# A change to a kernel

A Trainium2 kernel in raw Bass. Each change is traced through the code before it is run; then its result is given, and at the end why.

## The inputs

From the reference program:

~~~python
kernel_name = 'mk_adaln_ffn_d2_seqx_r4_1f9117'
~~~

The reference program's inputs, by name, type and shape:

~~~text
x: float32 [4, 512, 512]
fside_BxSxS_0: float32 [4, 512, 512]
cond_512: float32 [4, 128]
L0_cond_w: float32 [512]
L0_cond_u: float32 [512]
L0_ffn_gate_up_packed: int32 [2816, 64]
L0_ffn_gate_up_scales: float16 [4, 2816]
L0_ffn_down_packed: int32 [512, 176]
L0_ffn_down_scales: float16 [11, 512]
L1_cond_w: float32 [512]
L1_cond_u: float32 [512]
L1_ffn_ln_gamma: float32 [512]
L1_ffn_ln_beta: float32 [512]
L1_ffn_spline_bases: float32 [64, 8, 16]
L1_ffn_spline_slopes: float32 [64, 8, 16]
L1_ffn_output_scale: float32 [64]
~~~

## The kernel

This version passes the check below. Parts that the changes do not touch are left out, as marked.

~~~python
from contextlib import ExitStack
import concourse.bass as bass
import numpy as np
from concourse import mybir
B, T, C = 4, 512, 512
P = 128
CT = C // P
TC = T // P
NCH = B * TC
INNER = 1408
PAIRS = INNER // P
TD = 128
TILES, SLICE, GRID = 64, 8, 16
CLUSTERS = TILES // 8
FULL = 2
REST = PAIRS - 4 * FULL
BIG = float(2.0 ** 126)
SEED = float(0x7EF311C3)
E30 = float(np.exp(np.float64(30.0)))
SELECT_AT = 2
UNPACK = (2, 2, 1, 1, 1, 1, 1, 1, 1, 1, 0)
GATHER_AT = 3
N_POOL = 11
PLACES0 = (0, 2, 3, 4, 6, 8, 9, 10, 11, 12, 14)
PLACES = (-1, 2, 4, 5, 7, 8, 10, 11, 12, 13)
ROUND = float(2 ** 23)
SEED_E = 0.0506
def reciprocal_factors():
    cheb = np.polynomial.chebyshev.Chebyshev([0, 0, 0, 0, 0, 1]).convert(kind=np.polynomial.Polynomial)
    top = float(cheb(1 / SEED_E))
    num = np.array([1.0 if i == 0 else 0.0 for i in range(6)]) - cheb.coef / top / SEED_E ** np.arange(6)
    quot, _ = np.polynomial.polynomial.polydiv(num, np.array([1.0, -1.0]))
    roots = np.polynomial.polynomial.polyroots(quot)
    roots = [r for r in roots if r.imag > 0]
    lead = np.sqrt(quot[4])
    return [(float(np.sqrt(lead)), float(-np.sqrt(lead) * r.real), float(lead * r.imag ** 2)) for r in roots]
def build_program(nc, xT, kT, x, cond, w0, w1, u0, u1, gu_pack, gu_scale, dn_pack, dn_scale,
# ... lines 38 to 40 left out
    ALU, ACT, AX = mybir.AluOpType, mybir.ActivationFunctionType, mybir.AxisListType.X
# ... lines 42 to 52 left out
    with ctx:
        def sb(name, shape, dt):
            return ctx.enter_context(nc.sbuf_tensor(name, shape, dt))
        def sem(name):
            return ctx.enter_context(nc.semaphore(name))
# ... lines 58 to 70 left out
        E = sb("E", [P, T], f32)
        vs = sb("vs", [P, 2, T], f32)
        ekv = sb("ekv", [P, T], f32)
        EU = sb("EU", [P, 2, T], f32)
        F = sb("F", [P, 2, 2, T], f32)
        G = sb("G", [P, 2, 2, T], f32)
# ... lines 77 to 94 left out
        decay = sb("decay", [P, 2, CT, B], f32)
        kappa = sb("kappa", [P, 2, CT, B], f32)
# ... lines 97 to 103 left out
        stat = sb("stat", [P, 9, TC], f32)
        shq = sb("shq", [P, 3], i32)
        junk = sb("junk", [P, 2, C], bf16)
# ... lines 107 to 116 left out
        DN = (FULL + REST) * C
        gp_i = z_i[:, 0:2 * INNER]
        dp_i = z_i[:, 2 * INNER:2 * INNER + DN]
        PIECE, GP, NBUF = 1024, 4 * INNER, 3
# ... lines 121 to 131 left out
        KNOTS = SLICE * GRID
# ... lines 133 to 135 left out
        tab_rest = EU[:, :, :].rearrange("p a b -> p (a b)")[0:TILES, 0:2 * KNOTS]
        tab_part = ekv[:, :].bitcast(bf16)[0:TILES, 0:6 * KNOTS].rearrange("p (a b) -> p a b", a=3)
        looked = xTb[:, :, :].rearrange("p a b -> p (a b)")
        looked_s = F[:, :, :, :].rearrange("p a b c -> p (a b c)")
        gi = E[:, 0:NCH * SLICE].rearrange("p (c j) -> p c j", j=SLICE)
        gt = E[:, NCH * SLICE:2 * NCH * SLICE].rearrange("p (c j) -> p c j", j=SLICE)
        bs = E[:, 2 * NCH * SLICE:4 * NCH * SLICE].rearrange("p (i n) -> p i n", i=2)
        knot_hot = kbuf[:, :, :].rearrange("p a b -> p (a b)").bitcast(bf16)[:, 0:NCH * KNOTS]
        ps = ctx.enter_context(nc.psum_tensor("ps", [P, 8, 512], f32))
        Y0, TR0 = 4, 6
        names = ("side_loaded_0 side_loaded_1 first_rows_loaded channels_loaded rows_loaded "
                 "gate_up_codes_loaded down_codes_loaded gate_up_scales_loaded down_scales_loaded "
                 "decay_inputs_loaded late_inputs_loaded spline_tables_loaded out_stored numbers_made "
                 "half_set scales_high scales_low weights_high weights_low cond_summed cond_tanh_ready "
                 "decay_scale_ready rate_exp_ready mixing_scales_ready shifts_set words_shifted "
                 "words_packed code_placed sign_carried value_masked slopes_summed slope_signs_ready "
                 "slope_diagonal_ready slope_signs_spread slope_signs_copied ranks_ready ranges_started "
                 "identity_ready side_capped exp_ready value_scaled exp_value_ready own_exp_ready "
                 "own_exp_scaled edge_set forward_scanned backward_scanned own_value_ready "
# ... lines 155 to 167 left out
        SSQ, RS, SUM, NMEAN, VAR, RSTD, VAREPS, SSQEPS, NBIAS = range(9)
        def rev(ap):
            return ap[:, ::-1]
# ... lines 171 to 189 left out
        def value(i):
            return code[i % NBUF][:, 0:unpack[i][1] * unpack[i][2]].bitcast(f16).rearrange("p (m n) -> p m n", m=unpack[i][1])
        def factor(i, scales):
            _, nt, n, (_, _, cols), _, _ = unpack[i]
            if i >= PAIRS + 4:
                return scales[:, cols].rearrange("p (m n) -> p m n", m=nt)
            return scales[:, cols].unsqueeze(1).broadcast_to([P, nt, n])
        def unpack_with(j):
            return list(range(5, PAIRS + 6))[sum(UNPACK[:j]):sum(UNPACK[:j + 1])]
        places = [PLACES0] + [PLACES] * (B - 2) + [()]
        def mixing(b, i):
            if i not in places[b]:
                return None, None, None
            start = 7 if b == 0 else 8 * (b + 1)
            end = 8 * (b + 2)
            k = start + places[b].index(i)
            return (k if k < end else None, k - 1 if (b == 0 or k > start) and k <= end else None,
                    k - 2 if b == 0 or k > start + 1 else None)
        def splits(b, i):
            if i < PAIRS or b == B - 1:
                return []
            ready = {m: max(PAIRS, places[b][steps.index((b + 1, m, 0)) - (7 if b == 0 else 8 * (b + 1)) + 2])
                     for m in range(CT)}
            return [m for m in range(CT) if ready[m] == i]
        by_pool = list(range(N_POOL))
        by_dve = list(range(N_POOL, NCH))
        by_act = [c for c in by_pool if c % 4 > 0]
        def chosen_bank(b):
            half_bank = ps[0:TILES, (4, 4, 5, 0)[b], :].bitcast(bf16)
            return half_bank[:, (b == 1) * TC * P:((b == 1) + 1) * TC * P]
        def table_bank(i):
            return (6, 7, 4, 5, 6, 7, 1, 2)[i]
        block = ctx.enter_context(nc.Block())
        @block.sync
        def _(sp):
            def load_k(n):
                b, m, _ = steps[first_of[n]]
                if n >= 2:
                    sp.wait_ge(s["own_exp_ready"], last_of[n - 2] + 1)
                    sp.wait_ge(s["value_scaled"], n - 1)
                    sp.wait_ge(s["side_capped"], n - 1)
                sp.dma_start(kbuf[:, n % 2, :], kT[m, :, b, :]).then_inc(s["side_loaded_%d" % (n % 2)], 16)
            def load_x(b):
                if b > 0:
                    sp.wait_ge(s["input_low"], 4 * b)
                sp.dma_start(xTb[:, :, :], xT[:, :, b, :].rearrange("m p t -> p m t")).then_inc(s["channels_loaded"], 16)
            load_k(0)
            for l, (wv, uv) in enumerate(((w0, u0), (w1, u1))):
                sp.dma_start(wl[:, l, :], wv).then_inc(s["decay_inputs_loaded"], 16)
                sp.dma_start(ul[:, l, :], uv).then_inc(s["decay_inputs_loaded"], 16)
            sp.dma_start(Tg[:, 1, :], cond.rearrange("(o b) t -> o (b t)", o=1).broadcast_to([P, B * TD])).then_inc(s["decay_inputs_loaded"], 16)
            sp.dma_start(gp_i, gu_pack).then_inc(s["gate_up_codes_loaded"], 16)
            sp.dma_start(gs_h, gu_scale).then_inc(s["gate_up_scales_loaded"], 16)
            load_k(1)
            load_x(0)
            sp.dma_start(dp_i, dn_pack).then_inc(s["down_codes_loaded"], 16)
            sp.dma_start(ds_h, dn_scale).then_inc(s["down_scales_loaded"], 16)
            sp.dma_start(Tg[0:TILES, 0, 0:SLICE * GRID], slopes.rearrange("t j g -> t (j g)")).then_inc(s["late_inputs_loaded"], 16)
            sp.dma_start(gam[:, :], gamma.rearrange("(o n) -> o n", o=1).broadcast_to([P, C])).then_inc(s["late_inputs_loaded"], 16)
            sp.dma_start(bet[:, :], beta.rearrange("(o n) -> o n", o=1).broadcast_to([P, C])).then_inc(s["late_inputs_loaded"], 16)
            sp.dma_start(z[:, 0:TC, :], x[0].rearrange("(c p) n -> p c n", p=P)).then_inc(s["first_rows_loaded"], 16)
            for n in range(2, 10):
                load_k(n)
            load_x(1)
            for n in range(10, 12):
                load_k(n)
            sp.wait_ge(s["weights_low"], PAIRS + 6)
            sp.wait_ge(s["weights_high"], PAIRS + 6)
            for b in range(1, B):
                sp.dma_start(z[:, TC * b:TC * (b + 1), :],
                             x[b].rearrange("(c p) n -> p c n", p=P)).then_inc(s["rows_loaded"], 16)
            for n in range(12, 14):
                load_k(n)
            load_x(2)
            for n in range(14, 18):
                load_k(n)
            load_x(3)
            for n in range(18, 20):
                load_k(n)
            sp.wait_ge(s["quotient_ready"], len(steps))
            sp.dma_start(tab[:, 0:KNOTS], bases.rearrange("t j g -> t (j g)")).then_inc(s["spline_tables_loaded"], 16)
            sp.dma_start(tab[:, KNOTS:], slopes.rearrange("t j g -> t (j g)")).then_inc(s["spline_tables_loaded"], 16)
            sp.dma_start(lookt[:, 2:3], oscale.rearrange("(t a) -> t a", a=1)).then_inc(s["spline_tables_loaded"], 16)
            order = sorted([(i / len(by_pool), "pool_finished", i + 1, c) for i, c in enumerate(by_pool)]
                           + [((i + len(by_dve)) / 2 / len(by_dve), "dve_finished", i + 1, c) for i, c in enumerate(by_dve)])
            for _, name, n, c in order:
                sp.wait_ge(s[name], n)
                sp.dma_start(out[c // TC, (c % TC) * P:(c % TC + 1) * P, :], z[:, c, :]).then_inc(s["out_stored"], 16)
            sp.wait_ge(s["out_stored"], 16 * NCH)
        @block.gpsimd
        def _(g):
# ... lines 281 to 297 left out
            def exponentials(n):
                g.wait_ge(s["exp_ready"], n + 1)
                g.wait_ge(s["value_scaled"], n + 1)
                if n > 0:
                    g.wait_ge(s["forward_scanned"], 2 * last_of[n - 1] + 2)
                g.tensor_tensor(ekv[:, :], E[:, :], vs[:, n % 2, :], ALU.mult).then_inc(s["exp_value_ready"], 1)
            def seeded(k):
                i = k % 2
                g.wait_ge(s["own_value_ready"], k + 1)
                g.wait_ge(s["backward_scanned"], 2 * k + 2)
                g.tensor_tensor(G[:, i, 1, :], G[:, i, 1, :], F[:, i, 1, :], ALU.add).then_inc(s["numerator_summed"], 1)
                g.wait_ge(s["seed_ready"], k + 1)
                g.tensor_tensor(EU[:, i, :], G[:, i, 0, :], F[:, i, 0, :], ALU.mult).then_inc(s["denominator_seeded"], 1)
                g.wait_ge(s["numerator_summed"], k + 1)
                g.tensor_tensor(G[:, i, 1, :], G[:, i, 1, :], F[:, i, 0, :], ALU.mult).then_inc(s["numerator_seeded"], 1)
            def slot(k):
                if k < len(steps) and fresh[k]:
                    exponentials(shares[k])
                seeded(k - 1)
            def split_base(b, ms=range(CT)):
                for m in ms:
                    g.wait_ge(s["input_high"], 4 * b + m + 1)
                    g.tensor_tensor(base_lo[:, m, :], xTb[:, m, :], base_hi[:, m, :], ALU.subtract).then_inc(s["input_low"], 1)
            def slope_signs():
                g.wait_ge(s["slope_signs_ready"], 1)
                g.affine_select(out=sgn[0:TILES, :].rearrange("p (t j) -> p t j", j=SLICE),
                                in_=ts[0:TILES, 1, 0:SLICE].unsqueeze(1).broadcast_to([TILES, TILES, SLICE]),
                                compare_op=ALU.is_equal, fill=0.0, base=0,
                                pattern=[[-1, TILES], [0, SLICE]], channel_multiplier=1).then_inc(s["slope_diagonal_ready"], 1)
            def low_product(i):
                _, nt, n, (_, sb_, cols), (_, lo), _ = unpack[i]
                g.wait_ge(s["value_masked"], i + 1)
                g.wait_ge(s["scales_low"], 1 if i < PAIRS else 2)
                g.tensor_tensor(lo, value(i), factor(i, sb_), ALU.mult).then_inc(s["weights_low"], 1)
            exponentials(0)
# ... lines 333 to 340 left out
            def rows(t, first=True, second=True, scan=None, weigh=None):
                c, c1 = t % TC, (t - 1) % TC
                if second:
                    g.wait_ge(s["variance_ready"], t)
                    g.tensor_tensor(stat[:, RSTD, c1:c1 + 1], stat[:, VAREPS, c1:c1 + 1], half[:, :], ALU.pow).then_inc(s["variance_root"], 1)
                if first:
                    g.wait_ge(s["y_mean_square"], t + 1)
                    g.tensor_tensor(stat[:, RS, c:c + 1], stat[:, SSQEPS, c:c + 1], half[:, :], ALU.pow).then_inc(s["y_root"], 1)
                if scan is not None and fresh[scan]:
                    exponentials(shares[scan])
                if second:
                    g.wait_ge(s["normalised"], t)
                    g.tensor_tensor(xf[:, c1, :], xf[:, c1, :], gam[:, :], ALU.mult).then_inc(s["gamma_applied"], 1)
                if weigh is not None:
                    seeded(weigh)
                if first:
                    g.wait_ge(s["mixed_ready"], t + 1)
                    g.tensor_tensor(z[:, t, :], z[:, t, :], xf[:, c, :], ALU.add).then_inc(s["residual_added"], 1)
            def select_slice(b, n=TC):
                g.wait_ge(s["tile_chosen"], b + 1)
                g.wait_ge(s["beta_applied"], TC * b + n)
                g.tensor_tensor(xf[:, 0:n, :].rearrange("p c (t j) -> p (c t) j", j=SLICE),
                                xf[:, 0:n, :].rearrange("p c (t j) -> p (c t) j", j=SLICE),
                                onehot[:, TC * b:TC * b + n, :].rearrange("p c t -> p (c t)").unsqueeze(2)
                                .broadcast_to([P, n * TILES, SLICE]), ALU.mult).then_inc(s["slice_selected"], 1)
            def mix(b, i):
                scan, weigh, _ = mixing(b, i)
                if scan is not None and fresh[scan] and i < PAIRS:
                    exponentials(shares[scan])
                if weigh is not None:
                    seeded(weigh)
# ... lines 372 to 406 left out
        def _(a):
# ... lines 408 to 412 left out
            a.activation(tf[:, 1, :], tf[:, 0, :], ACT.Tanh, scale=0.5).then_inc(s["cond_tanh_ready"], 1)
            def compact(n, dst, src, waits):
                a.wait_ge(s["words_shifted"], waits)
                if n == 1:
                    a.wait_ge(s["words_packed"], 1)
                a.activation(dst, src.bitcast(u16)[:, ::2], ACT.Copy).then_inc(s["words_packed"], 1)
            def sign_carry(i):
                n = unpack[i][1] * unpack[i][2]
                a.wait_ge(s["code_placed"], unpack[i][5])
                a.activation(code[i % NBUF][:, 0:n], code[i % NBUF][:, 0:n], ACT.Copy, bias=float(0x7000)).then_inc(s["sign_carried"], 1)
            def exponentials(n):
                b, m, _ = steps[first_of[n]]
                a.wait_ge(s["side_capped"], n + 1)
                a.activation(E[:, :], E[:, :], ACT.Exp).then_inc(s["exp_ready"], 1)
                if n >= 2:
                    a.wait_ge(s["own_value_ready"], last_of[n - 2] + 1)
                    a.wait_ge(s["exp_value_ready"], n - 1)
                a.activation(vs[:, n % 2, :], kbuf[:, n % 2, :], ACT.Copy, scale=sc[:, b:b + 1]).then_inc(s["value_scaled"], 1)
            def own_exp(k):
                b, m, l = steps[k]
                i = k % 2
                if not fresh[k]:
                    a.wait_ge(s["side_capped"], shares[k] + 1)
                if k >= 2:
                    a.wait_ge(s["factor_squared"], 2 * k - 2)
                a.activation(EU[:, i, :], kbuf[:, shares[k] % 2, :], ACT.Exp, bias=ul[:, l, m:m + 1]).then_inc(s["own_exp_ready"], 1)
                a.wait_ge(s["own_exp_ready"], k + 1)
                a.activation(EU[:, i, :], EU[:, i, :], ACT.Copy, scale=kappa[:, l, m, b:b + 1]).then_inc(s["own_exp_scaled"], 1)
            def seed(k):
                i = k % 2
                a.wait_ge(s["denominator_floored"], k + 1)
                a.activation(F[:, i, 0, :].bitcast(i32), G[:, i, 0, :].bitcast(i32), ACT.Copy, scale=-1.0, bias=SEED).then_inc(s["seed_ready"], 1)
            def squares(k):
                i = k % 2
                a.wait_ge(s["numerator_seeded"], k + 1)
                for (sl, tt, _), dst in zip(factors, (F[:, i, 1, :], F[:, i, 0, :])):
                    a.activation(dst, EU[:, i, :], ACT.Square, scale=-sl, bias=sl + tt).then_inc(s["factor_squared"], 1)
            def tanh_x(b, m):
                if m == 0:
                    a.wait_ge(s["channels_loaded"], 16 * (b + 1))
                a.activation(xTb[:, m, :], xTb[:, m, :], ACT.Tanh, scale=0.5).then_inc(s["gate_tanh_ready"], 1)
            def slot(k):
                if k >= 2:
                    squares(k - 2)
                if fresh[k]:
                    exponentials(shares[k])
                own_exp(k)
                if k >= 1:
                    seed(k - 1)
                if steps[k][2] == 0:
                    tanh_x(steps[k][0], steps[k][1])
            def split_base(b, ms=range(CT)):
                for m in ms:
                    a.wait_ge(s["input_ready"], 4 * b + m + 1)
                    if b > 0:
                        a.wait_ge(s["gate_up_ready"], PAIRS * b)
                    a.activation(base_hi[:, m, :], xTb[:, m, :], ACT.Copy).then_inc(s["input_high"], 1)
# ... lines 470 to 494 left out
                    split_base(0)
            def rows(t, first=True, second=True, third=True, mixes=(None, None, None)):
                c, c1, c2 = t % TC, (t - 1) % TC, (t - 2) % TC
                if second:
                    a.wait_ge(s["mean_ready"], t)
                    a.activation(junk[:, 1, :], xf[:, c1, :], ACT.Square, bias=stat[:, NMEAN, c1:c1 + 1],
                                 accum_out=stat[:, VAR, c1:c1 + 1]).then_inc(s["deviations_summed"], 1)
                if first:
                    a.wait_ge(s["y_ready"], t + 1)
                    a.activation(junk[:, 0, :], ps[:, Y0 + c, :], ACT.Square, accum_out=stat[:, SSQ, c:c + 1]).then_inc(s["y_squares_summed"], 1)
                if third:
                    a.wait_ge(s["beta_applied"], t - 1)
                    if t > 2:
                        a.wait_ge(s["tile_scores_ready"], t - 2)
                    a.activation(sgn[:, :], xf[:, c2, :], ACT.Sign).then_inc(s["signs_ready"], 1)
                if second:
                    a.wait_ge(s["variance_root"], t)
                    a.activation(stat[:, NBIAS, c1:c1 + 1], stat[:, NMEAN, c1:c1 + 1], ACT.Copy, scale=stat[:, RSTD, c1:c1 + 1]).then_inc(s["shift_ready"], 1)
                    a.wait_ge(s["shift_ready"], t)
                    a.wait_ge(s["residual_added"], t)
                    a.activation(xf[:, c1, :], xf[:, c1, :], ACT.Identity, scale=stat[:, RSTD, c1:c1 + 1],
                                 bias=stat[:, NBIAS, c1:c1 + 1]).then_inc(s["normalised"], 1)
                if first and mixes[1] is not None:
                    seed(mixes[1])
                if first and mixes[0] is not None and fresh[mixes[0]]:
                    exponentials(shares[mixes[0]])
                if first:
                    a.wait_ge(s["x1_ready"], t + 1)
                    a.activation(Tg[:, c % 2, :], z[:, t, :], ACT.Tanh, scale=0.5).then_inc(s["x1_tanh_ready"], 1)
                    if mixes[2] is not None:
                        squares(mixes[2])
                    a.wait_ge(s["mixed_ready"], t + 1)
                    a.activation(stat[:, NMEAN, c:c + 1], stat[:, SUM, c:c + 1], ACT.Copy, scale=-1.0 / C).then_inc(s["mean_ready"], 1)
            def q1_rows(b):
                for c in range(TC):
                    t = TC * b + c
                    a.wait_ge(s["quotient_turned"], t + 1)
                    if b > 0:
                        a.wait_ge(s["slice_ready"], b)
                    a.activation(xf[:, c, :].rearrange("p (r q m) -> p m q r", q=2, m=CT),
                                 ps[:, Y0 + c, :].rearrange("p (m q r) -> p m q r", m=CT, q=2),
                                 ACT.Copy).then_inc(s["quotient_rows"], 1)
            def copy_chosen(b):
                a.wait_ge(s["chosen_turned"], TC * (b + 1))
                if b == 0:
                    a.wait_ge(s["quotient_ready"], len(steps))
                a.activation(ohT[:, TC * P * b:TC * P * (b + 1)], chosen_bank(b), ACT.Copy).then_inc(s["chosen_copied"], 1)
            def copy_tables(pairs):
                for i in pairs:
                    a.wait_ge(s["tables_looked_up"], i + 1)
                    a.wait_ge(s["input_low"], B * CT)
                    both = ps[:, table_bank(i), :].rearrange("p (c k) -> p c k", c=2)
                    for dst, cols in ((looked, slice(0, KNOTS)), (looked_s, slice(KNOTS, 2 * KNOTS))):
                        a.activation(dst[:, 2 * KNOTS * i:2 * KNOTS * (i + 1)].rearrange("p (c k) -> p c k", c=2),
                                     both[:, :, cols], ACT.Copy).then_inc(s["tables_copied"], 1)
            def mix(b, i):
                scan, weigh, _ = mixing(b, i)
                if scan is not None:
                    if fresh[scan] and i < PAIRS:
                        exponentials(shares[scan])
                    own_exp(scan)
                if weigh is not None and i < PAIRS:
                    seed(weigh)
                if weigh is not None and steps[weigh][2] == 0:
                    tanh_x(*steps[weigh][:2])
            def gate_tanh(b, j):
                e = PAIRS * b + j
                a.wait_ge(s["gate_up_ready"], e + 1)
                if j >= 2:
                    a.wait_ge(s["hidden_low"], e - 1)
                elif b > 0:
                    a.wait_ge(s["hidden_low"], PAIRS * b)
                    a.wait_ge(s["mixed_ready"], TC * b)
                a.activation(Tg[:, j % 2, :], ps[:, 2 * (j % 2), :], ACT.Tanh, scale=2.0).then_inc(s["silu_tanh_ready"], 1)
            for b in range(B):
                mix(b, -1)
                gate_tanh(b, 0)
                for j in range(PAIRS):
# ... lines 573 to 586 left out
                    mix(b, j)
                    if not early and j + 1 < PAIRS:
                        gate_tanh(b, j + 1)
                    if j == (4 if b == 0 else GATHER_AT + 1):
                        q1_rows(b)
                    if b == B - 1 and j == 6:
                        for i in range(B - 1):
                            copy_chosen(i)
                    if b == B - 1 and j == 8:
                        copy_tables(range(4))
                    if b == B - 1 and j == 10:
                        copy_tables(range(4, 6))
                for c in range(TC):
                    rows(TC * b + c, second=c > 0, third=c > 1, mixes=mixing(b, PAIRS + c))
                    mix(b, PAIRS + c)
                    split_base(b + 1, splits(b, PAIRS + c))
            rows(NCH, first=False)
            rows(NCH + 1, first=False, second=False)
            copy_chosen(B - 1)
            copy_tables([2 * (B - 1), 2 * B - 1])
            for i, c in enumerate(by_act):
# ... lines 608 to 610 left out
                for j in range(SLICE):
                    last = a.activation(Tg[:, i % 2, j::SLICE], onehot[:, c, :], ACT.Copy, scale=xs[:, c, j:j + 1])
                last.then_inc(s["act_product_ready"], 1)
        @block.tensor
        def _(pe):
            pe.wait_ge(s["slope_diagonal_ready"], 1)
            pe.wait_ge(s["ones_set"], 1)
            nc.tensor.matmul(ps[:, TR0, :], ones[:, :], sgn[0:TILES, :], start=True, stop=True).then_inc(s["slope_signs_spread"], 1)
            pe.wait_ge(s["identity_ready"], 3)
            def product(j, part, m):
                cols = slice(2 * P * j + P * part, 2 * P * j + P * (part + 1))
                dst = ps[:, 2 * (j % 2) + part, :]
                nc.tensor.matmul(dst, wg_hi[:, m, cols], base_hi[:, m, :], start=(m == 0), stop=False)
                nc.tensor.matmul(dst, wg_hi[:, m, cols], base_lo[:, m, :], start=False, stop=False)
                return nc.tensor.matmul(dst, wg_lo[:, m, cols], base_hi[:, m, :], start=False, stop=(m == CT - 1))
            def turn_chosen(b):
                pe.wait_ge(s["tile_chosen"], b + 1 + (b == B - 1))
                for c in range(TC):
                    nc.tensor.transpose(chosen_bank(b)[:, c * P:(c + 1) * P], onehot[:, TC * b + c, :], identh[:, :]).then_inc(s["chosen_turned"], 1)
            def look_up(pairs):
                for i in pairs:
                    pe.wait_ge(s["chosen_copied"], i // 2 + 1)
                    for c in range(2 * i, 2 * i + 2):
                        for part in range(3):
                            last = nc.tensor.matmul(ps[:, table_bank(i), 2 * KNOTS * (c % 2):2 * KNOTS * (c % 2 + 1)],
                                                    ohT[:, c * P:(c + 1) * P], tab_part[:, part, :], start=(part == 0), stop=(part == 2))
                    last.then_inc(s["tables_looked_up"], 1)
            for b in range(B):
                for j in range(PAIRS):
                    e = PAIRS * b + j
                    if b == 0:
                        pe.wait_ge(s["weights_low"], j + 1)
                        pe.wait_ge(s["weights_high"], j + 1)
                    if j >= 2:
                        pe.wait_ge(s["hidden_ready"], e - 1)
                    elif b > 0:
                        pe.wait_ge(s["hidden_ready"], PAIRS * b)
                    if j == 0 and b > 0:
                        for m in range(CT):
                            pe.wait_ge(s["input_low"], CT * b + m + 1)
                            for jj in range(2):
                                for part in range(2):
                                    last = product(jj, part, m)
                                if m == CT - 1:
                                    last.then_inc(s["gate_up_ready"], 1)
                    elif j > 1 or b == 0:
                        for part in range(2):
                            for m in range(CT):
                                if b == j == part == 0:
                                    pe.wait_ge(s["input_low"], m + 1)
                                last = product(j, part, m)
                        last.then_inc(s["gate_up_ready"], 1)
                    if j == (4 if b == 0 else 1):
                        pe.wait_ge(s["quotient_ready"], 8 * (b + 1))
                        for c in range(TC):
                            if b == 0:
                                pe.wait_ge(s["slope_signs_copied"], 1)
                            else:
                                pe.wait_ge(s["x1_ready"], TC * (b - 1) + c + 1)
                            for m in range(CT):
                                last = nc.tensor.transpose(ps[:, Y0 + c, P * m:P * (m + 1)],
                                                           q1[:, m, P * c:P * (c + 1)], ident[:, :])
                            last.then_inc(s["quotient_turned"], 1)
                    if b == B - 1 and j == 5:
                        pe.wait_ge(s["quotient_rows"], NCH)
                        for i in range(B - 1):
                            turn_chosen(i)
                    if b == B - 1 and j == 8:
                        pe.wait_ge(s["tables_in_parts"], 3)
                        pe.wait_ge(s["chosen_copied"], B - 1)
                        look_up(range(4))
                    if b == B - 1 and j == 10:
                        pe.wait_ge(s["tables_copied"], 4)
                        look_up(range(4, 6))
                if b == 0:
                    pe.wait_ge(s["weights_low"], PAIRS + 6)
                    pe.wait_ge(s["weights_high"], PAIRS + 6)
                for c in range(TC):
                    t = TC * b + c
                    pe.wait_ge(s["quotient_rows"], t + 1)
                    if b == B - 1:
                        pe.wait_ge(s["tables_copied"], 8 if c < 2 else 12)
                    dst = ps[:, Y0 + c, :]
                    for j in range(PAIRS):
                        if c == 0:
                            pe.wait_ge(s["hidden_low"], PAIRS * b + j + 1)
                        rows = slice(P * c, P * (c + 1))
                        nc.tensor.matmul(dst, h_hi[:, j, rows], wd_hi[:, j, :], start=(j == 0), stop=False)
                        nc.tensor.matmul(dst, h_hi[:, j, rows], wd_lo[:, j, :], start=False, stop=False)
                        last = nc.tensor.matmul(dst, h_lo[:, j, rows], wd_hi[:, j, :], start=False, stop=(j == PAIRS - 1))
                    last.then_inc(s["y_ready"], 1)
            turn_chosen(B - 1)
            look_up([2 * (B - 1), 2 * B - 1])
            pe.wait_ge(s["ranges_updated"], 2 * B)
            for i in range(2):
                nc.tensor.transpose(ps[0:TILES, 3, P * i:P * (i + 1)], run[:, i, :], ident[:, :]).then_inc(s["ranges_turned"], 1)
            pe.wait_ge(s["ranges_in_parts"], 3)
            for c in range(NCH):
                last = nc.tensor.matmul(ps[:, Y0, 9 * c:9 * (c + 1)], ohT[:, c * P:(c + 1) * P],
                                        look_part[:, :, :].rearrange("p a b -> p (a b)"), start=True, stop=True)
            last.then_inc(s["range_looked_up"], 1)
        @block.vector
        def _(v):
            count = {}
            def await_step(sem, n):
                count[sem] = count.get(sem, 0) + n
                v.wait_ge(sem, count[sem])
            def link(ins, sem=s["chain_step"]):
                ins.then_inc(sem, 1)
                await_step(sem, 1)
# ... lines 721 to 732 left out
            def products(i):
                _, nt, n, (sa, _, _), (hi, _), _ = unpack[i]
                v.wait_ge(s["sign_carried"], i + 1)
                bits = code[i % NBUF][:, 0:nt * n]
                nc.vector.tensor_scalar(bits, bits, 0x8FFF, None, ALU.bitwise_and).then_inc(s["value_masked"], 1)
                v.wait_ge(s["value_masked"], i + 1)
                v.wait_ge(s["scales_low"], 1 if i < PAIRS else 2)
                nc.vector.tensor_tensor(hi, value(i), factor(i, sa), ALU.mult).then_inc(s["weights_high"], 1)
            def exponentials(n):
                v.wait_ge(s["side_loaded_%d" % (n % 2)], 16 * (n // 2 + 1))
                if n > 0:
                    v.wait_ge(s["exp_value_ready"], n)
                    v.wait_ge(s["forward_scanned"], 2 * last_of[n - 1] + 2)
                nc.vector.tensor_scalar(E[:, :], kbuf[:, n % 2, :], 30.0, None, ALU.min).then_inc(s["side_capped"], 1)
            def scans(k):
                b, m, l = steps[k]
                i = k % 2
                d = decay[:, l, m, b:b + 1]
                v.wait_ge(s["exp_ready"], shares[k] + 1)
                if k >= 2:
                    v.wait_ge(s["quotient_ready"], k - 1)
                for dst, src in enumerate((E, ekv)):
                    if dst == 1:
                        v.wait_ge(s["exp_value_ready"], shares[k] + 1)
                    nc.vector.tensor_tensor_scan(F[:, i, dst, :], d.broadcast_to([P, T]), src[:, :], 0.0,
                                                 ALU.mult, ALU.add).then_inc(s["forward_scanned"], 1)
                for dst in range(2):
                    v.wait_ge(s["forward_scanned"], 2 * k + dst + 1)
                    nc.vector.tensor_scalar(G[:, i, dst, T - 1:T], F[:, i, dst, T - 1:T], kappa[:, l, m, b:b + 1], None,
                                            ALU.mult).then_inc(s["edge_set"], 1)
                for dst in range(2):
                    v.wait_ge(s["edge_set"], 2 * k + dst + 1)
                    nc.vector.tensor_tensor_scan(rev(G[:, i, dst, 0:T - 1]), d.broadcast_to([P, T - 1]),
                                                 rev(F[:, i, dst, 0:T - 1]), G[:, i, dst, T - 1:T],
                                                 ALU.mult, ALU.add).then_inc(s["backward_scanned"], 1)
            def own_weight(k):
                b, m, l = steps[k]
                i = k % 2
                v.wait_ge(s["own_exp_scaled"], k + 1)
                v.wait_ge(s["backward_scanned"], 2 * k + 2)
                nc.vector.scalar_tensor_tensor(F[:, i, 1, :], EU[:, i, :], cap[:, l, m, b:b + 1], vs[:, shares[k] % 2, :],
                                               ALU.min, ALU.mult).then_inc(s["own_value_ready"], 1)
            def add_own(k):
                if k is not None:
                    b, m, l = steps[k]
                    i = k % 2
                    nc.vector.scalar_tensor_tensor(G[:, i, 0, :], EU[:, i, :], cap[:, l, m, b:b + 1], G[:, i, 0, :],
                                                   ALU.min, ALU.add).then_inc(s["denominator_summed"], 1)
            def floor_under(k):
                if k is not None:
                    b, m, l = steps[k]
                    i = k % 2
                    v.wait_ge(s["denominator_summed"], k + 1)
                    nc.vector.tensor_scalar(G[:, i, 0, :], G[:, i, 0, :], floor[:, l, m, b:b + 1], None, ALU.max).then_inc(s["denominator_floored"], 1)
            def first_factor(k):
                if k is not None:
                    i = k % 2
                    v.wait_ge(s["numerator_seeded"], k + 1)
                    v.wait_ge(s["factor_squared"], 2 * k + 1)
                    nc.vector.scalar_tensor_tensor(G[:, i, 1, :], F[:, i, 1, :], factors[0][2], G[:, i, 1, :],
                                                   ALU.add, ALU.mult).then_inc(s["first_factor_applied"], 1)
# ... lines 794 to 803 left out
            def gate_input(k):
                if k is not None and steps[k][2] == 0:
                    b, m, _ = steps[k]
                    v.wait_ge(s["quotient_ready"], k + 1)
                    v.wait_ge(s["gate_tanh_ready"], based_at[(b, m)] + 1)
                    nc.vector.scalar_tensor_tensor(xTb[:, m, :], xTb[:, m, :], 1.0, G[:, k % 2, 1, :], ALU.add, ALU.mult).then_inc(s["input_ready"], 1)
            def weigh_and_divide(w, r):
                add_own(w)
                first_factor(r)
                floor_under(w)
                second_factor(r)
                gate_input(r)
            def slot(k):
                if fresh[k]:
                    exponentials(shares[k])
                if k >= 1:
                    own_weight(k - 1)
                weigh_and_divide(k - 1 if k >= 1 else None, k - 2 if k >= 2 else None)
                scans(k)
# ... lines 823 to 827 left out
            v.wait_ge(s["cond_tanh_ready"], 1)
            v.wait_ge(s["rate_exp_ready"], 2)
            nc.vector.tensor_scalar(tf[:, 2, :], tf[:, 1, :], 0.25, 0.75, ALU.mult, ALU.add).then_inc(s["decay_scale_ready"], 1)
            nc.vector.tensor_scalar(sc[:, :], tf[:, 1, :], 0.05, 0.45, ALU.mult, ALU.add).then_inc(s["mixing_scales_ready"], 1)
            v.wait_ge(s["decay_scale_ready"], 1)
            flat = [t[:, :, :, :].rearrange("p l m b -> p (l m b)") for t in (decay, kappa, cap, floor)]
            link(nc.vector.tensor_tensor(decay[:, :, :, :].rearrange("p l m b -> p (l m) b"),
                                         wl[:, :, :].rearrange("p l m -> p (l m)").unsqueeze(2).broadcast_to([P, 2 * CT, B]),
                                         tf[:, 2, :].unsqueeze(1).broadcast_to([P, 2 * CT, B]), ALU.mult))
            link(nc.vector.tensor_scalar(flat[0], flat[0], 1.0 - 2.0 ** -24, None, ALU.min))
            link(nc.vector.tensor_scalar(flat[1], flat[0], -1.0, 1.0, ALU.mult, ALU.add))
            link(nc.vector.scalar_tensor_tensor(flat[1], flat[0], 1.0, flat[1], ALU.add, ALU.mult))
            link(nc.vector.reciprocal(flat[1], flat[1]))
            nc.vector.tensor_scalar(flat[2], flat[1], E30, None, ALU.mult).then_inc(s["mixing_scales_ready"], 1)
            nc.vector.tensor_scalar(flat[3], flat[1], 1e-8, None, ALU.mult).then_inc(s["mixing_scales_ready"], 1)
            v.wait_ge(s["mixing_scales_ready"], 3)
            slot(0)
            v.wait_ge(s["shifts_set"], 2)
            v.wait_ge(s["gate_up_codes_loaded"], 16)
            nc.vector.tensor_scalar(gp_i, gp_i, shq[:, 1:2], None, ALU.logical_shift_right).then_inc(s["words_shifted"], 1)
            exponentials(1)
# ... lines 849 to 859 left out
            for k in range(2, 7):
# ... lines 861 to 871 left out
                if k == 4:
                    v.wait_ge(s["slope_signs_spread"], 1)
                    nc.vector.tensor_copy(sig[:, :], ps[:, TR0, :]).then_inc(s["slope_signs_copied"], 1)
                if k == 5:
                    v.wait_ge(s["scales_high"], 2)
                    nc.vector.scalar_tensor_tensor(dn_b, ds_h, 16384.0, dn_a, ALU.mult, ALU.subtract).then_inc(s["scales_low"], 1)
            def rows(t, first=True, second=True, third=True, mixes=(None, None, None), start=None):
                c, c1, c2 = t % TC, (t - 1) % TC, (t - 2) % TC
                scan, w, r = mixes
                if second:
                    v.wait_ge(s["deviations_summed"], t)
                    nc.vector.tensor_scalar(stat[:, VAREPS, c1:c1 + 1], stat[:, VAR, c1:c1 + 1], 1.0 / C, 1e-5,
                                            ALU.mult, ALU.add).then_inc(s["variance_ready"], 1)
                if third:
                    v.wait_ge(s["gamma_applied"], t - 1)
                    nc.vector.tensor_tensor(xf[:, c2, :], xf[:, c2, :], bet[:, :], ALU.add).then_inc(s["beta_applied"], 1)
                if first:
                    v.wait_ge(s["y_squares_summed"], t + 1)
                    nc.vector.tensor_scalar(stat[:, SSQEPS, c:c + 1], stat[:, SSQ, c:c + 1], 1.0 / C, 1e-6 / 64.0,
                                            ALU.mult, ALU.add).then_inc(s["y_mean_square"], 1)
                if start:
                    start()
                if scan is not None and fresh[scan] and w is not None:
                    own_weight(w)
                add_own(w)
                if third:
                    v.wait_ge(s["signs_ready"], t - 1)
                    nc.vector.tensor_tensor(sgn[:, :], sgn[:, :], sig[:, :], ALU.mult).then_inc(s["signs_matched"], 1)
                floor_under(w)
                if first:
                    v.wait_ge(s["y_root"], t + 1)
                    v.wait_ge(s["first_rows_loaded" if t < TC else "rows_loaded"], 16 if t < TC else 16 * (B - 1))
                    nc.vector.scalar_tensor_tensor(z[:, t, :], ps[:, Y0 + c, :], stat[:, RS, c:c + 1], z[:, t, :],
                                                   ALU.mult, ALU.add).then_inc(s["x1_ready"], 1)
                if third:
                    v.wait_ge(s["signs_matched"], t - 1)
                    nc.vector.tensor_reduce(ts[:, c2, :], sgn[:, :].rearrange("p (t j) -> p t j", j=SLICE), axis=AX, op=ALU.add).then_inc(s["tile_scores_ready"], 1)
                if not first:
                    first_factor(r)
                if first:
                    v.wait_ge(s["x1_tanh_ready"], t + 1)
                    v.wait_ge(s["quotient_rows"], t + 1)
                    nc.vector.scalar_tensor_tensor(xf[:, c, :], Tg[:, c % 2, :], 1.0, xf[:, c, :], ALU.add, ALU.mult,
                                                   accum_out=stat[:, SUM, c:c + 1]).then_inc(s["mixed_ready"], 1)
                    first_factor(r)
                second_factor(r)
                gate_input(r)
                if scan is not None:
                    scans(scan)
            def split_base(b, ms):
                for m in ms:
                    v.wait_ge(s["input_high"], CT * b + m + 1)
                    nc.vector.tensor_tensor(base_lo[:, m, :], xTb[:, m, :], base_hi[:, m, :], ALU.subtract).then_inc(s["input_low"], 1)
# ... lines 925 to 968 left out
            def mix(b, i):
                scan, weighs, divides = mixing(b, i)
                if weighs is not None and scan is not None and fresh[scan]:
                    own_weight(weighs)
                weigh_and_divide(weighs, divides)
                if scan is not None:
                    scans(scan)
            def mix_first(b, i):
                scan, weighs, _ = mixing(b, i)
                if scan is not None and fresh[scan]:
                    exponentials(shares[scan])
                elif weighs is not None:
                    own_weight(weighs)
            def three_parts(full, rest, parts, sem):
                src = full
                for i in range(3):
                    nc.vector.tensor_copy(parts[:, i, :], src).then_inc(sem, 1)
                    if i < 2:
                        await_step(sem, 1)
                        link(nc.vector.tensor_tensor(rest, src, parts[:, i, :], ALU.subtract))
                        src = rest
            v.wait_ge(s["ranks_ready"], 2)
            v.wait_ge(s["ranges_started"], 2)
            for b in range(B):
                mix_first(b, -1)
                mix(b, -1)
                for j in range(PAIRS):
                    e = PAIRS * b + j
                    v.wait_ge(s["silu_tanh_ready"], e + 1)
                    nc.vector.scalar_tensor_tensor(Tg[:, j % 2, :], Tg[:, j % 2, :], 1.0, ps[:, 2 * (j % 2), :], ALU.add, ALU.mult).then_inc(s["silu_ready"], 1)
                    mix_first(b, j)
                    v.wait_ge(s["silu_ready"], e + 1)
                    nc.vector.tensor_tensor(Tg[:, j % 2, :], Tg[:, j % 2, :], ps[:, 2 * (j % 2) + 1, :], ALU.mult).then_inc(s["hidden_ready"], 1)
                    if b > 0 and j < 2:
                        rows(TC * b + j, first=False, second=j == 0, mixes=mixing(b, j))
# ... lines 1004 to 1077 left out
            def product(i):
                c = by_dve[i]
                if i >= 2:
                    v.wait_ge(s["dve_finished"], i - 1)
                nc.vector.tensor_tensor(addend(i).rearrange("p (t j) -> p t j", j=SLICE),
                                        onehot[:, c, :].unsqueeze(2).broadcast_to([P, TILES, SLICE]),
                                        xs[:, c, :].unsqueeze(1).broadcast_to([P, TILES, SLICE]), ALU.mult).then_inc(s["dve_product_ready"], 1)
            def addend(i):
                return q1[:, i % 2, :]
# ... lines 1087 to 1092 left out
def kernel(x, fside_BxSxS_0, cond_512, L0_cond_w, L0_cond_u, L0_ffn_gate_up_packed, L0_ffn_gate_up_scales,
# ... lines 1094 to 1130 left out
    for name, a in arrays.items():
        a = np.ascontiguousarray(a)
        feed[f"in_{name}"] = a
        args.append(nc.dram_tensor(f"in_{name}", a.shape, mybir.dt.from_np(a.dtype), kind="ExternalInput").ap())
    args.append(nc.dram_tensor("out_0", (B, T, C), mybir.dt.float32, kind="ExternalOutput").ap())
# ... lines 1136 to 1139 left out
~~~

## The check

Each version is built for the chip and then run in the instruction-level simulator with its race detector on. The run must end, and the outputs must be finite and agree with the reference within bounds. A version can fail by a data race, a semaphore race, a deadlock, NaN or inf, wrong values, a read of memory that it has not written, or a refusal by the build. The simulator fills memory that was never written with NaN and refuses most reads of bytes that still belong to an earlier tile.

## Change 1, to the kernel above

~~~diff
--- before.py
+++ after.py
@@ -142,7 +142,8 @@
         bs = E[:, 2 * NCH * SLICE:4 * NCH * SLICE].rearrange("p (i n) -> p i n", i=2)
         knot_hot = kbuf[:, :, :].rearrange("p a b -> p (a b)").bitcast(bf16)[:, 0:NCH * KNOTS]
         ps = ctx.enter_context(nc.psum_tensor("ps", [P, 8, 512], f32))
-        Y0, TR0 = 4, 6
+        Y0, TR0, YB = 4, 6, 3
+        decay_ps = ps[:, 7, 0:2 * CT * B]
         names = ("side_loaded_0 side_loaded_1 first_rows_loaded channels_loaded rows_loaded "
                  "gate_up_codes_loaded down_codes_loaded gate_up_scales_loaded down_scales_loaded "
                  "decay_inputs_loaded late_inputs_loaded spline_tables_loaded out_stored numbers_made "
@@ -218,7 +219,9 @@
             half_bank = ps[0:TILES, (4, 4, 5, 0)[b], :].bitcast(bf16)
             return half_bank[:, (b == 1) * TC * P:((b == 1) + 1) * TC * P]
         def table_bank(i):
-            return (6, 7, 4, 5, 6, 7, 1, 2)[i]
+            return (4, 5, 6, 4, 5, 6, 1, 2)[i]
+        def y_bank(c):
+            return ps[:, Y0 + c % YB, :]
         block = ctx.enter_context(nc.Block())
         @block.sync
         def _(sp):
@@ -501,7 +504,7 @@
                                  accum_out=stat[:, VAR, c1:c1 + 1]).then_inc(s["deviations_summed"], 1)
                 if first:
                     a.wait_ge(s["y_ready"], t + 1)
-                    a.activation(junk[:, 0, :], ps[:, Y0 + c, :], ACT.Square, accum_out=stat[:, SSQ, c:c + 1]).then_inc(s["y_squares_summed"], 1)
+                    a.activation(junk[:, 0, :], y_bank(c), ACT.Square, accum_out=stat[:, SSQ, c:c + 1]).then_inc(s["y_squares_summed"], 1)
                 if third:
                     a.wait_ge(s["beta_applied"], t - 1)
                     if t > 2:
@@ -532,7 +535,7 @@
                     if b > 0:
                         a.wait_ge(s["slice_ready"], b)
                     a.activation(xf[:, c, :].rearrange("p (r q m) -> p m q r", q=2, m=CT),
-                                 ps[:, Y0 + c, :].rearrange("p (m q r) -> p m q r", m=CT, q=2),
+                                 y_bank(c).rearrange("p (m q r) -> p m q r", m=CT, q=2),
                                  ACT.Copy).then_inc(s["quotient_rows"], 1)
             def copy_chosen(b):
                 a.wait_ge(s["chosen_turned"], TC * (b + 1))
@@ -593,9 +596,9 @@
                         for i in range(B - 1):
                             copy_chosen(i)
                     if b == B - 1 and j == 8:
-                        copy_tables(range(4))
+                        copy_tables(range(3))
                     if b == B - 1 and j == 10:
-                        copy_tables(range(4, 6))
+                        copy_tables(range(3, 6))
                 for c in range(TC):
                     rows(TC * b + c, second=c > 0, third=c > 1, mixes=mixing(b, PAIRS + c))
                     mix(b, PAIRS + c)
@@ -660,15 +663,17 @@
                                     pe.wait_ge(s["input_low"], m + 1)
                                 last = product(j, part, m)
                         last.then_inc(s["gate_up_ready"], 1)
-                    if j == (4 if b == 0 else 1):
+                    if j == (4 if b == 0 else 1) or j == 5:
                         pe.wait_ge(s["quotient_ready"], 8 * (b + 1))
-                        for c in range(TC):
+                        for c in (range(YB, TC) if j == 5 else range(YB)):
                             if b == 0:
                                 pe.wait_ge(s["slope_signs_copied"], 1)
                             else:
-                                pe.wait_ge(s["x1_ready"], TC * (b - 1) + c + 1)
+                                pe.wait_ge(s["x1_ready"], TC * b if c % YB == 0 else TC * (b - 1) + c + 1)
+                            if c >= YB:
+                                pe.wait_ge(s["quotient_rows"], TC * b + c - YB + 1)
                             for m in range(CT):
-                                last = nc.tensor.transpose(ps[:, Y0 + c, P * m:P * (m + 1)],
+                                last = nc.tensor.transpose(y_bank(c)[:, P * m:P * (m + 1)],
                                                            q1[:, m, P * c:P * (c + 1)], ident[:, :])
                             last.then_inc(s["quotient_turned"], 1)
                     if b == B - 1 and j == 5:
@@ -678,19 +683,21 @@
                     if b == B - 1 and j == 8:
                         pe.wait_ge(s["tables_in_parts"], 3)
                         pe.wait_ge(s["chosen_copied"], B - 1)
-                        look_up(range(4))
+                        look_up(range(3))
                     if b == B - 1 and j == 10:
-                        pe.wait_ge(s["tables_copied"], 4)
-                        look_up(range(4, 6))
+                        pe.wait_ge(s["tables_copied"], 6)
+                        look_up(range(3, 6))
                 if b == 0:
                     pe.wait_ge(s["weights_low"], PAIRS + 6)
                     pe.wait_ge(s["weights_high"], PAIRS + 6)
                 for c in range(TC):
                     t = TC * b + c
-                    pe.wait_ge(s["quotient_rows"], t + 1)
-                    if b == B - 1:
-                        pe.wait_ge(s["tables_copied"], 8 if c < 2 else 12)
-                    dst = ps[:, Y0 + c, :]
+                    pe.wait_ge(s["quotient_rows"], TC * (b + 1))
+                    if c >= YB:
+                        pe.wait_ge(s["x1_ready"], t - YB + 1)
+                    if b == B - 1 and c < YB:
+                        pe.wait_ge(s["tables_copied"], 8 + 2 * c)
+                    dst = y_bank(c)
                     for j in range(PAIRS):
                         if c == 0:
                             pe.wait_ge(s["hidden_low"], PAIRS * b + j + 1)
@@ -747,7 +754,7 @@
             def scans(k):
                 b, m, l = steps[k]
                 i = k % 2
-                d = decay[:, l, m, b:b + 1]
+                d = decay_ps[:, (l * CT + m) * B + b:(l * CT + m) * B + b + 1]
                 v.wait_ge(s["exp_ready"], shares[k] + 1)
                 if k >= 2:
                     v.wait_ge(s["quotient_ready"], k - 1)
@@ -756,12 +763,11 @@
                         v.wait_ge(s["exp_value_ready"], shares[k] + 1)
                     nc.vector.tensor_tensor_scan(F[:, i, dst, :], d.broadcast_to([P, T]), src[:, :], 0.0,
                                                  ALU.mult, ALU.add).then_inc(s["forward_scanned"], 1)
+                v.wait_ge(s["forward_scanned"], 2 * k + 2)
+                nc.vector.tensor_scalar(G[:, i, :, T - 1:T], F[:, i, :, T - 1:T], kappa[:, l, m, b:b + 1], None,
+                                        ALU.mult).then_inc(s["edge_set"], 1)
+                v.wait_ge(s["edge_set"], k + 1)
                 for dst in range(2):
-                    v.wait_ge(s["forward_scanned"], 2 * k + dst + 1)
-                    nc.vector.tensor_scalar(G[:, i, dst, T - 1:T], F[:, i, dst, T - 1:T], kappa[:, l, m, b:b + 1], None,
-                                            ALU.mult).then_inc(s["edge_set"], 1)
-                for dst in range(2):
-                    v.wait_ge(s["edge_set"], 2 * k + dst + 1)
                     nc.vector.tensor_tensor_scan(rev(G[:, i, dst, 0:T - 1]), d.broadcast_to([P, T - 1]),
                                                  rev(F[:, i, dst, 0:T - 1]), G[:, i, dst, T - 1:T],
                                                  ALU.mult, ALU.add).then_inc(s["backward_scanned"], 1)
@@ -834,9 +840,9 @@
             link(nc.vector.tensor_tensor(decay[:, :, :, :].rearrange("p l m b -> p (l m) b"),
                                          wl[:, :, :].rearrange("p l m -> p (l m)").unsqueeze(2).broadcast_to([P, 2 * CT, B]),
                                          tf[:, 2, :].unsqueeze(1).broadcast_to([P, 2 * CT, B]), ALU.mult))
-            link(nc.vector.tensor_scalar(flat[0], flat[0], 1.0 - 2.0 ** -24, None, ALU.min))
-            link(nc.vector.tensor_scalar(flat[1], flat[0], -1.0, 1.0, ALU.mult, ALU.add))
-            link(nc.vector.scalar_tensor_tensor(flat[1], flat[0], 1.0, flat[1], ALU.add, ALU.mult))
+            link(nc.vector.tensor_scalar(decay_ps, flat[0], 1.0 - 2.0 ** -24, None, ALU.min))
+            link(nc.vector.tensor_scalar(flat[1], decay_ps, -1.0, 1.0, ALU.mult, ALU.add))
+            link(nc.vector.scalar_tensor_tensor(flat[1], decay_ps, 1.0, flat[1], ALU.add, ALU.mult))
             link(nc.vector.reciprocal(flat[1], flat[1]))
             nc.vector.tensor_scalar(flat[2], flat[1], E30, None, ALU.mult).then_inc(s["mixing_scales_ready"], 1)
             nc.vector.tensor_scalar(flat[3], flat[1], 1e-8, None, ALU.mult).then_inc(s["mixing_scales_ready"], 1)
@@ -901,7 +907,7 @@
                 if first:
                     v.wait_ge(s["y_root"], t + 1)
                     v.wait_ge(s["first_rows_loaded" if t < TC else "rows_loaded"], 16 if t < TC else 16 * (B - 1))
-                    nc.vector.scalar_tensor_tensor(z[:, t, :], ps[:, Y0 + c, :], stat[:, RS, c:c + 1], z[:, t, :],
+                    nc.vector.scalar_tensor_tensor(z[:, t, :], y_bank(c), stat[:, RS, c:c + 1], z[:, t, :],
                                                    ALU.mult, ALU.add).then_inc(s["x1_ready"], 1)
                 if third:
                     v.wait_ge(s["signs_matched"], t - 1)
~~~

### Trace

**Step 1, the hunks in order.**
- Constants: `YB = 3` and `decay_ps = ps[:, 7, 0:2 * CT * B]`, 32 fp32 columns of bank 7.
- `table_bank` becomes (4,5,6,4,5,6,1,2). `y_bank(c)` gives banks 4,5,6,4.
- ACT `rows` and `q1_rows` read `y_bank(c)`.
- ACT `copy_tables` is split 3 + 3.
- PE transposes: c=0..2 at j=4 (b=0) or j=1, and c=3 at j=5. The waits on `x1_ready` and `quotient_rows` change.
- PE `look_up` is split 3 + 3, with `tables_copied` at 6.
- PE y product: new waits on `quotient_rows`, `x1_ready` and `tables_copied`.
- DVE `scans`: `d` comes from `decay_ps`; the two edge operations become one, so `edge_set` gains 1 per step.
- DVE setup: the clamp writes `decay_ps`, and two later operations read it.
- DVE `rows` reads `y_bank(c)`.

**Step 2, bank 7.** Who else writes it? The old `table_bank` used 7 for pairs 1 and 5, and y c=3 used Y0+3=7. Both have moved away. Printed PE targets are now 0..3 (`product`), `y_bank` 4..6, TR0=6, the chosen banks 4,4,5,0, the table banks, bank 3 for ranges, and Y0=4. None is 7, so no zero region clears it and no engine collides there.

**Step 3, is decay_ps written before it is read, and at the same index?** `link(nc.vector.tensor_scalar(decay_ps, flat[0], ...))` writes 2·4·4=32 columns, and `link` waits for its completion. `flat` is ordered (l m b), and `scans` reads column (l·CT+m)·B+b. For l=1, m=3, b=3 that is 31, the last column. The clamp no longer updates `decay`, but the printed readers after it use `decay_ps`.

**Step 4, legality of the operands.** The PSUM write is fp32. The Trainium skill's PSUM page allows a VectorE instruction one tensor input from PSUM. The forward scan takes d (PSUM) and E or ekv (SBUF); the backward scan takes d and F, with the initial value from G in SBUF. `scalar_tensor_tensor(flat[1], decay_ps, 1.0, flat[1])` also has one. All stay on VectorE, and none on GpSimd.

**Step 5, edges.** Does the merged operation start too soon? It waits for `forward_scanned` 2k+2, so both F halves are complete. k=0: 2; k=10: 22; k=31: 64. It writes G[:, i, 0 and 1, T-1], shape [P,2,1], with kappa as the per-partition scalar. The backward scans wait for `edge_set` k+1: 1, 11, 32. With one increment per step the count agrees. G of step k-2 is still protected by the `quotient_ready` k-1 wait ahead of the scans and, for the read in `gate_input`, by the `forward_scanned` 2k+2 wait. The printed waits on `edge_set` are only these.

**Step 6, transposes, b=0.** PE j=4 writes c=0,1,2 to banks 4,5,6. Bank 6 held the slope signs, which DVE reads; `slope_signs_copied` 1 closes that. At j=5, c=3 goes to bank 4 and waits for `quotient_rows` 0+3-3+1=1, so ACT has read c=0.

Does this cycle with ACT? ACT runs `gate_tanh(0,5)` before `q1_rows(0)` and needs `gate_up_ready` 6. PE issues product 5 before its c=3 transpose, having needed only `hidden_ready` 4 (pairs 0..3). ACT then copies c=0, PE turns c=3, and ACT meets `quotient_turned` 4. No cycle.

**Step 7, transposes, b>0.** For b=1, c=0 waits for `x1_ready` 4. Bank 4's last reader is y row t=3, whose x1 gives the fourth count. c=1 waits for 4·0+2=2 (bank 5, t=1), and c=2 for 3 (bank 6, t=2). At j=5, c=3 waits for `quotient_rows` 4+1=5. For b=3 the values are 12, 10, 11 and 13. ACT's squares of y are covered too, since x1 follows `y_root`, which follows `y_squares_summed`. `q1_rows(b)` sits at ACT j=4, after `gate_tanh(b,5)`, so the order of step 6 repeats. It also waits for `slice_ready` b, whose producer is partly left out; that wait predates PE's new stop. PE's product 5 is already issued when it stops.

**Step 8, q1 lifetime.** The c=3 transpose reads `q1[:, m, 384:512]` later than before. Can batch b+1 overwrite q1 first? The write is in `second_factor`, which is left out; the guard cannot be read.

If the guard awaits all of `quotient_turned`, does it lock? b=0, i=4 is place index 3: scan 10, weigh 9, divide 8. DVE would stop in `second_factor(8)`, after `floor_under(9)`. ACT's `seed(9)` is fed, and of the hidden results PE j=5 needs only those up to pair 3. For b=1, i=4 divides 16 and i=5 divides 17, with the same freedom. No printed line makes a cycle.

**Step 9, y products.** All c first require `quotient_rows` 4(b+1), so no q1 row remains unread in banks 4..6. For c=3, `x1_ready` t-2: b=0 gives 1, b=3 gives 13, exactly the row c=0 that shares bank 4. Row c=0 in ACT and DVE needs only `y_ready` for its own t, so c=3 is not needed for it. Rows c=1,2 use banks 5 and 6, with no reader left from the batch before.

**Step 10, chosen and look-up banks, b=3.** At j=5 the c=3 transpose precedes `turn_chosen`, which waits for `quotient_rows` 16, so banks 4 and 5 are drained. At j=8 `look_up(range(3))` waits for `chosen_copied` 3 and writes 4,5,6. ACT j=8 copies three pairs, two increments each, giving 6. PE j=10 waits for 6 and refills 4,5,6 with pairs 3..5; ACT j=10 copies them, giving 8, 10, 12. y waits are 8+2c = 8, 10, 12 for banks 4, 5, 6. Each count names its own pair.

**Step 11, tail.** The range look-up writes bank 4, whose last reader is now x1 of t=15 rather than t=12. PE has no printed `x1_ready` 16 wait. Is it still ordered? `turn_chosen(3)` waits for `tile_chosen` 5, the extra count for the last batch. Row 15's path is x1, mix, normalise, beta, sign, `tile_scores`, then the choice. `choose` is left out, but choosing the last rows needs those scores. PE also waits for `ranges_updated` 8 and `ranges_in_parts` 3. Pairs 6 and 7 use banks 1 and 2 as before, and bank 0 for the choice is unchanged.

**Step 12, forecast.** No fault is established. The riskiest new access is the bank 4 reuse by c=3; `quotient_rows` TC·b+c-YB+1 and `x1_ready` t-YB+1 close it. The remaining doubt is the unseen q1 guard of step 8. A pass is expected.

Verdict before the run: it passes the check (chance of passing: 87 in 100).

### Result

The version passed the check. It also gave the right result on a Trainium2 chip.

## Why change 1 passed

A near version deadlocked:

~~~text
DeadlockException: Deadlock detected!
simulate(): machine quiescent with 16 timeline(s) still parked — deadlock:
  Core 0: ACT waits for PE, PE waits for ACT.
  Core 0: ACT is stuck at I-1059 (EventSemaphore, just before kernel.py:571): gate_up_ready (Sem161) is 5 and must be >= 6. PE I-2183 (Matmult, kernel.py:628) would add 1, but comes 28 instructions after I-2153, where PE is stuck; 38 more instructions would add to it.
  Core 0: PE is stuck at I-2153 (Matmult, kernel.py:676): quotient_rows (Sem168) is 0 and must be >= 1. ACT I-1062 (Activation, kernel.py:537) would add 1, but comes 2 instructions after I-1059, where ACT is stuck; 15 more instructions would add to it.
[cut]
~~~

From that version to this one:

~~~diff
--- before.py
+++ after.py
@@ -664,7 +664,7 @@
                                 last = product(j, part, m)
                         last.then_inc(s["gate_up_ready"], 1)
-                    if j == (4 if b == 0 else 1):
+                    if j == (4 if b == 0 else 1) or j == 5:
                         pe.wait_ge(s["quotient_ready"], 8 * (b + 1))
-                        for c in range(TC):
+                        for c in (range(YB, TC) if j == 5 else range(YB)):
                             if b == 0:
                                 pe.wait_ge(s["slope_signs_copied"], 1)
@@ -908,5 +908,5 @@
                     v.wait_ge(s["y_root"], t + 1)
                     v.wait_ge(s["first_rows_loaded" if t < TC else "rows_loaded"], 16 if t < TC else 16 * (B - 1))
-                    nc.vector.scalar_tensor_tensor(z[:, t, :], ps[:, Y0 + c, :], stat[:, RS, c:c + 1], z[:, t, :],
+                    nc.vector.scalar_tensor_tensor(z[:, t, :], y_bank(c), stat[:, RS, c:c + 1], z[:, t, :],
                                                    ALU.mult, ALU.add).then_inc(s["x1_ready"], 1)
                 if third:
~~~

The easiest place to break was the transpose for c=3. With `YB = 3` it reuses bank 4 of c=0, so PE must first wait for ACT's copy: `pe.wait_ge(s["quotient_rows"], TC * b + c - YB + 1)`, which is 1 for b=0.

ACT makes that copy in `q1_rows(b)`, placed after `gate_tanh(b, 5)`, which needs `gate_up_ready` 6. In the near version all four c stood at PE's j=4, after only five products. The message shows exactly this: ACT stuck with `gate_up_ready` at 5 needing 6, PE stuck with `quotient_rows` at 0 needing 1, each awaited increment lying behind the other engine's stop.

Here `range(YB, TC) if j == 5 else range(YB)` puts c=3 after product 5. That product waits for `hidden_ready` 4 and, at b=0, `weights_low` and `weights_high` 6, none of which needs the c=0 copy, so ACT gets its sixth count, copies c=0 and releases PE. The rule comes from the code's in-order streams and the message: an increment queued behind a blocked wait does not arrive before that wait is met, and where each engine's awaited increment lies behind the other engine's stop, it never arrives.

The near version's other differing line read `ps[:, Y0 + c, :]`, which for c=3 is bank 7, now holding `decay_ps`, while y sits in bank 4. Likely a read of memory that it has not written, since only the 32 columns of `decay_ps` are written in bank 7; not run, since the deadlock came first. `y_bank(c)` corrects it.

The trace in hindsight. The forecast was right. Step 6 decided it: it asked the exact question of the near version's deadlock and closed it by product 5 preceding the c=3 transpose. Its "only `hidden_ready` 4" is false as written: at b=0 the same product also waits for `weights_low` and `weights_high` 6; the conclusion stands. Recounted and holding: `x1_ready` 12, 10, 11 and `quotient_rows` 13 in step 7; places 10, 9, 8 in step 8; `x1_ready` 1 and 13 in step 9; `tables_copied` 6, then 8, 10, 12 in step 10.

Step 8 rested on the left-out `second_factor`, step 7 on the producer of `slice_ready`, whose increment is not printed, and step 11 on the left-out `choose`. The pass shows that none of them deadlocks or races in the simulator, and the chip run gave the right result; neither prints the guards.

To carry over. When a change makes fewer PSUM banks serve the same rows, find where the engine that frees the reused bank stands in its own stream, and check that everything it awaits before the freeing copy is issued ahead of the new wait.
